# A change to a kernel

A Trainium2 kernel in raw Bass. Each change is traced through the code before it is run; then its result is given, and at the end why.

## The inputs

The reference program's inputs, by name, type and shape:

~~~text
x: float32 [12500, 32]
src: int32 [400000]
dst: int32 [400000]
edge_attr_4: float32 [400000, 4]
edge_attr_8: float32 [400000, 8]
L0_gnn_W1: float32 [8, 64]
L0_gnn_b1: float32 [64]
L0_gnn_W2: float32 [64, 64]
L0_gnn_b2: float32 [64]
L0_gnn_W3: float32 [64, 256]
L0_gnn_b3: float32 [256]
L0_gnn_Ws: float32 [8, 8]
L0_gnn_Wv: float32 [8, 8]
L1_gnn_attn_w: float32 [64]
~~~

## The kernel

This version passes the check below. Parts that the changes do not touch are left out, as marked.

~~~python
from contextlib import ExitStack
import concourse.bass as bass
from concourse import mybir
ALU = mybir.AluOpType
ACT = mybir.ActivationFunctionType
AX = mybir.AxisListType.X
F32 = mybir.dt.float32
I32 = mybir.dt.int32
P = 128
N, D = 12500, 32
E = 400000
T = E // P
MUL, NB, HR = 8, 8, 64
NTP = 4 * MUL * MUL
GT = 6
GC = GT * P
HC = GC // 2
SLOTS = 4
HALF = SLOTS // 2
ITERS = T // (GT * SLOTS)
CT = SLOTS * GT
PIECE = 8
LAST = ITERS * SLOTS
LAST_T = ITERS * CT
REST = T - LAST_T
XW = 3 * MUL + 3 * MUL
NC = 6
assert 0 < REST <= GT and ITERS % 2 == 0 and SLOTS % 2 == 0 and D // PIECE == SLOTS
NP_, NJ = 125, 100
FIRSTS = 800
ROW = E // FIRSTS
SEARCHES = 103
assert NP_ * NJ == N and NJ + 2 <= SEARCHES < ITERS and SEARCHES % 2 == 1
TW = D + 1
SW = D + 2
BT = 25
BLOCKS = T // BT
PAIRS = BLOCKS // 2
assert BLOCKS == 2 * PAIRS + 1
NBATCH = 4
BJ = NJ // NBATCH
SJ = 512 // D
TPAD = (ITERS + 1) * SLOTS * GT
SPAD = max(TPAD, (BLOCKS + 1) * BT)
ABSENT = 1 << 20
BLOCK_STEPS = 6
PART = 6
BIG = 1.0e30
EPS = 1e-5
def build(nc, x, x_wide, x_t, src, dst, dst_firsts, dst_edges, sh, radial_t, w1, b1, w2, b2, w3, b3, w_self,
          attn, base, nodes, out):
    dst_v = dst.rearrange("(p t) -> p t", p=P)
    dst_rows = dst.rearrange("(r c) -> r c", c=ROW)
    scan0 = nc.dram_tensor("scan0", (E, D), F32, kind="Internal").ap()
    scan1 = nc.dram_tensor("scan1", (E, SW), F32, kind="Internal").ap()
    table = nc.dram_tensor("table", (N, TW), F32, kind="Internal").ap()
    starts = nc.dram_tensor("starts", (E, 1), F32, kind="Internal").ap()
    scan0_v = scan0.rearrange("(p t) d -> p t d", p=P)
    scan1_v = scan1.rearrange("(p t) d -> p t d", p=P)
    starts_v = starts.rearrange("(p t) o -> p (t o)", p=P)
    table_v = table.rearrange("(p j) w -> p j w", p=NP_)
    out_v = out.rearrange("(p j) d -> p j d", p=NP_)
    with ExitStack() as ctx:
        def sb(name, shape, dt=F32):
            return ctx.enter_context(nc.sbuf_tensor(name, shape, dt))
        def pb(name, shape):
            return ctx.enter_context(nc.psum_tensor(name, shape, F32))
        def sem(name):
            return ctx.enter_context(nc.semaphore(name))
        w1s = sb("w1s", [2 * NB, P])
        b1s = sb("b1s", [P, 1])
        w2s = sb("w2s", [P, P])
        b2s = sb("b2s", [P, 1])
        w3s = sb("w3s", [P, NTP])
        wselfs = sb("wselfs", [D, D])
        attns = sb("attns", [P, 2 * D])
        bases = sb("bases", [P, 1])
        ident = sb("ident", [P, P])
        big = sb("big", [P, TPAD * 4])
        sh_v = big[:, :].rearrange("p (c k t) -> p c k t", k=4, t=CT)
        xts = big[0:D, 0:N].rearrange("d (j p) -> d j p", j=NJ)
        pen = big[:, 0:T]
        fill = big[:, T:2 * T]
        filled = big[:, 2 * T:3 * T]
        spare = big[:, 3 * T:4 * T]
        dstf = sb("dstf", [P, T])
        keep = sb("keep", [P, T])
        xs = sb("xs", [P, NJ, D])
        idx = sb("idx", [P, SLOTS, GT], I32)
        rad = sb("rad", [2 * NB, SLOTS, HC])
        rows = sb("rows", [P, SLOTS, GT, XW])
        hid1 = sb("hid1", [P, HC])
        hid2 = sb("hid2", [P, 2, GC])
        hv = sb("hv", [P, 2, HALF * GT, 3 * MUL])
        bprod = sb("bprod", [P, HALF * GT, 3, MUL])
        PA = GT * MUL * 3 * MUL
        prod_f = sb("prod", [P, 2 * 2 * PA])
        prod_a = [prod_f[:, 2 * i * PA:(2 * i + 1) * PA] for i in range(2)]
        prod_b = [prod_f[:, (2 * i + 1) * PA:(2 * i + 2) * PA] for i in range(2)]
        red = sb("red", [P, NC, MUL, CT])
        tmp = sb("tmp", [P, 3, MUL, CT])
        msgs_f = sb("msgs", [P, 120 * D])
        sums_f = sb("sums", [P, 120 * D])
        keep8 = sb("keep8", [P, 2, PIECE * CT])
        def msgs(m, tiles):
            return msgs_f[:, m * CT * D:m * CT * D + tiles * D].rearrange("p (d t) -> p d t", t=tiles)
        sums = [sums_f[:, i * CT * D:(i + 1) * CT * D].rearrange("p (t d) -> p t d", d=D) for i in range(2)]
        state = sb("state", [P, D])
        enter = sb("enter", [P, ITERS + 1])
        firsts = sb("firsts", [P, FIRSTS], I32)
        junk = sb("junk", [P, FIRSTS])
        nodes_s = sb("nodes_s", [P, SEARCHES + 1])
        firsts_less = sb("firsts_less", [P, SEARCHES + 1])
        junk_row = sb("junk_row", [P, ROW])
        half_firsts = sb("half_firsts", [P, 1])
        row_i = sb("row_i", [P, 1], I32)
        dst_row = sb("dst_row", [P, ROW], I32)
        rows_all = [sb(f"rows_all{i}", [P, NJ + 1]) for i in range(2)]
        cnt_all = sb("cnt_all", [P, SEARCHES])
        upto = [sb(f"upto{i}", [P, NJ + 1]) for i in range(2)]
        end_f = sb("end_f", [P, NJ])
        end_i = sb("end_i", [P, NJ], I32)
        start_i = sb("start_i", [P, NJ], I32)
        deg = sb("deg", [P, NJ])
        has = sb("has", [P, NJ])
        has_w = sb("has_w", [P, NJ])
        firsts_r = sb("firsts_r", [TW, P], I32)
        lasts_r = sb("lasts_r", [TW, P], I32)
        cont_r = sb("cont_r", [TW, P])
        chain_r = sb("chain_r", [TW, P])
        contpen_r = sb("contpen_r", [TW, P])
        chainpen_r = sb("chainpen_r", [TW, P])
# ... lines 133 to 145 left out
        q = [sb(f"q{i}", [P, BJ]) for i in range(6)]
        idx1 = sb("idx1", [P, 2, BT], I32)
        ring = prod_f[:, 0:2 * BT * TW].rearrange("p (k t w) -> p k t w", k=2, w=TW)
        score = sb("score", [P, 2, BT])
        diff = sb("diff", [P, 2, BT])
        got_f = [msgs_f[:, i * TW * BT:(i + 1) * TW * BT] for i in range(2)]
        got = [a.rearrange("p (f t) -> p f t", t=BT) for a in got_f]
        decay_f = msgs_f[:, 2 * TW * BT:3 * TW * BT]
        decay = decay_f.rearrange("p (f t) -> p f t", t=BT)
        enter1 = sb("enter1", [P, 1])
        run_at, run_size = 2 * BT * TW, 2 * (BT + 1) * SW
        run = prod_f[:, run_at:run_at + run_size].rearrange("p (k t w) -> p k t w", k=2, w=SW)
        hid = pb("hid", [P, 2, 512])
        tpw = [pb(f"tpw{i}", [P, 3 * 512]) for i in range(2)]
        def tpw_v(b):
            return tpw[b][:, 0:GT * NTP].rearrange("p (t c) -> p t c", t=GT)
        acc_f = [tpw[i][:, 0:TW * BT] for i in range(2)]
        acc = [a.rearrange("p (f t) -> p f t", t=BT) for a in acc_f]
        weights_in, w3_in, edges_in, x_in = sem("weights_in"), sem("w3_in"), sem("edges_in"), sem("x_in")
        cleared, w3_scaled, starts_zeroed = sem("cleared"), sem("w3_scaled"), sem("starts_zeroed")
# ... lines 166 to 170 left out
        layers_done, hid_ready = sem("layers_done"), sem("hid_ready")
        tpw_ready, tpw_used = sem("tpw_ready"), sem("tpw_used")
        hv_ready, bprod_ready, b_ready = sem("hv_ready"), sem("bprod_ready"), sem("b_ready")
        red_ready, scaled, msgs_ready = sem("red_ready"), sem("scaled"), sem("msgs_ready")
# ... lines 175 to 187 left out
        idx1_in = [sem(f"idx1_in{i}") for i in range(2)]
        ring_in = [sem(f"ring_in{i}") for i in range(2)]
        ring_used, block_step, exp_ready, row0_ready = sem("ring_used"), sem("block_step"), sem("exp_ready"), sem("row0_ready")
        run_ready, run_stored = sem("run_ready"), [sem(f"run_stored{i}") for i in range(2)]
# ... lines 192 to 195 left out
        def _(sp):
# ... lines 197 to 199 left out
            for k in range(2):
                sp.dma_start(idx1[:, k, :], src[:, k * BT:(k + 1) * BT]).then_inc(idx1_in[k], 16)
            sp.dma_start(rad[:, 0:HALF, :], radial_t[:, 0:HALF * HC]).then_inc(rad_in[0], 16)
            for half in range(2):
# ... lines 204 to 207 left out
            for half in range(2):
                units = slice(half * HR, (half + 1) * HR)
                sp.dma_start(w1s[half * NB:(half + 1) * NB, units], w1).then_inc(weights_in, 16)
                sp.dma_start(w2s[units, units], w2).then_inc(weights_in, 16)
            sp.dma_start(bases[:, :], base).then_inc(weights_in, 16)
            sp.dma_start(nodes_s[:, :], nodes).then_inc(weights_in, 16)
            sp.dma_start(firsts[:, :], dst_firsts.to_broadcast([P, FIRSTS])).then_inc(weights_in, 16)
            sp.wait_ge(cleared, 1)
            sp.dma_start(w3s[0:HR, :], w3).then_inc(w3_in, 16)
            sp.dma_start(w3s[HR:HR + 1, :], b3).then_inc(w3_in, 16)
            sp.wait_ge(cleared, 2)
            sp.dma_start(big[:, :], sh).then_inc(edges_in, 16)
            sp.dma_start(sums_f[:, 0:T].bitcast(I32), dst_v).then_inc(edges_in, 16)
            sp.dma_start(rad[:, HALF:SLOTS, :], radial_t[:, HALF * HC:SLOTS * HC]).then_inc(rad_in[1], 16)
            sp.dma_start(starts_v, msgs_f[:, 0:T]).then_inc(starts_zeroed, 16)
            sp.dma_start(firsts_r[:, :], dst_edges[0:1, :].to_broadcast([TW, P])).then_inc(edges_in, 16)
            sp.dma_start(lasts_r[:, :], dst_edges[1:2, :].to_broadcast([TW, P])).then_inc(edges_in, 16)
            sp.dma_start(wselfs[:, :], w_self).then_inc(x_in, 16)
            sp.dma_start(attns[:, :], attn.to_broadcast([P, 2 * D])).then_inc(x_in, 16)
            sp.dma_start(xs[0:NP_, :, :], x.rearrange("(p j) d -> p j d", p=NP_)).then_inc(x_in, 16)
            def refill(it):
                for h in range(2):
                    nxt = it * (SLOTS * GT) + (SLOTS + h * HALF) * GT
                    at = it * (SLOTS * HC) + (SLOTS + h * HALF) * HC
                    sp.wait_ge(rows_in[h], it * (16 * GT * HALF) + 16 * GT * HALF)
                    sp.dma_start(idx[:, h * HALF:(h + 1) * HALF, :],
                                 src[:, bass.ds(nxt, HALF * GT)]).then_inc(idx_in[h], 16)
                    sp.wait_ge(layers_done, it * SLOTS + (h + 1) * HALF)
                    sp.dma_start(rad[:, h * HALF:(h + 1) * HALF, :],
                                 radial_t[:, bass.ds(at, HALF * HC)]).then_inc(rad_in[h], 16)
            def store_sums(it, m):
                sp.wait_ge(sums_ready, it + 1)
                sp.dma_start(scan0_v[:, bass.ds(it * CT, CT), :], sums[m]).then_inc(sums_stored[m], 16)
            refill(0)
            with sp.Fori(0, ITERS // 2 - 1) as pair:
                for m in range(2):
                    refill(pair * 2 + m + 1)
                    store_sums(pair * 2 + m, m)
            refill(ITERS - 1)
            for m in range(2):
                store_sums(ITERS - 2 + m, m)
            sp.wait_ge(msgs_ready, ITERS + 1)
            sp.dma_start(xts, x_t).then_inc(x_t_in, 16)
            sp.wait_ge(sums_ready, ITERS + 1)
            sp.dma_start(scan0_v[:, LAST_T:T, :], sums[0][:, 0:REST, :]).then_inc(sums_stored[0], 16)
            for b in range(NBATCH):
                sp.wait_ge(h1_ready, b + 1)
                sp.dma_start(table_v[:, b * BJ:(b + 1) * BJ, :],
                             h1[0:NP_, b * BJ:(b + 1) * BJ, :]).then_inc(table_out, 16)
            sp.wait_ge(starts_out, 16 * NJ)
            sp.wait_ge(self_ready, -(-NJ // SJ))
            sp.dma_start(fill, starts_v).then_inc(fill_in, 16)
            def next_block(b, pair, k):
                sp.wait_ge(ring_in[k], pair * (16 * BT) + 16 * BT)
                sp.dma_start(idx1[:, k, :], src[:, bass.ds(b * BT + 2 * BT, BT)]).then_inc(idx1_in[k], 16)
            def store_block(b, k):
                sp.wait_ge(run_ready, b + 1)
                sp.dma_start(scan1_v[:, bass.ds(b * BT, BT), :], run[:, k, 1:BT + 1, :])\
                  .then_inc(run_stored[k], 16)
            with sp.Fori(0, PAIRS) as pair:
                for k in range(2):
                    next_block(pair * 2 + k, pair, k)
                    store_block(pair * 2 + k, k)
            store_block(BLOCKS - 1, 0)
            for b in range(NBATCH):
                sp.wait_ge(out_ready, b + 1)
                sp.dma_start(out_v[:, b * BJ:(b + 1) * BJ, :],
                             xs[0:NP_, b * BJ:(b + 1) * BJ, :]).then_inc(out_stored, 16)
            sp.wait_ge(out_stored, 16 * NBATCH)
            sp.wait_ge(idx_in[1], 16 * (ITERS + 1))
            sp.wait_ge(rad_in[1], 16 * (ITERS + 1))
            sp.wait_ge(idx1_in[1], 16 * (PAIRS + 1))
        @block.gpsimd
        def _(pool):
            def gather(dest, source, index):
                return pool.indirect_dma_start(out=dest, out_offset=None, in_=source,
                                               in_offset=bass.IndirectOffsetOnAxis(ap=index, axis=0))
            def scatter(dest, source, index):
                return pool.indirect_dma_start(out=dest, in_=source, in_offset=None,
                                               out_offset=bass.IndirectOffsetOnAxis(ap=index, axis=0),
                                               bounds_check=E - 1, oob_is_err=False)
            def gather_tiles(k):
                for t in range(GT):
                    gather(rows[:, k, t, :], x_wide[:, :], idx[:, k, t:t + 1]).then_inc(rows_in[k // HALF], 16)
            def gather_again(it, k):
                pool.wait_ge(tpw_used, it * SLOTS + k - 1)
                if k % HALF == 0:
                    pool.wait_ge(idx_in[k // HALF], it * 16 + 16)
                pool.nop(nofuse=True)
                gather_tiles(k)
            def gather_dst_row(it):
                pool.wait_ge(row_ready, it + 1)
                pool.nop(nofuse=True)
                gather(dst_row[:, :], dst_rows[:, :], row_i[:, :]).then_inc(dst_row_in, 16)
            def gather_block(b, pair, k):
                pool.wait_ge(ring_used, b + 1)
                pool.wait_ge(idx1_in[k], pair * 16 + 16)
                pool.nop(nofuse=True)
                for t in range(BT):
                    gather(ring[:, k, t, :], table[:, :], idx1[:, k, t:t + 1]).then_inc(ring_in[k], 16)
            def patch(scan, width, layer):
                gather(edge_row[:, 0:width], scan[:, :], first_i[:, :]).then_inc(edge_row_in, 16)
                pool.wait_ge(edge_new_ready, layer + 1)
                scatter(scan[:, :], edge_new[:, 0:width], first_i[:, :]).then_inc(edge_row_out, 16)
                pool.wait_ge(edge_row_out, 16 * (layer + 1))
            def gather_nodes(agg, scan, layer):
                for j in range(NJ):
                    gather(agg[:, j, :], scan[:, :], end_i[:, j:j + 1])\
                        .then_inc(batch_in[layer][j // BJ], 16)
            for k in range(SLOTS):
                if k % HALF == 0:
                    pool.wait_ge(idx_in[k // HALF], 16)
                gather_tiles(k)
            gather_dst_row(0)
            with pool.Fori(1, SEARCHES) as it:
                for k in range(SLOTS):
                    gather_again(it, k)
                gather_dst_row(it)
            with pool.Fori(SEARCHES, ITERS) as it:
                for k in range(SLOTS):
                    gather_again(it, k)
            gather_again(ITERS, 0)
            pool.memset(ident[:, :], 0.0).then_inc(ident_base, 1)
            pool.wait_ge(ident_base, 1)
            pool.affine_select(out=ident[:, :], in_=ident[:, :], compare_op=ALU.not_equal, fill=1.0,
                               base=0, pattern=[[-1, P]], channel_multiplier=1).then_inc(ident_ready, 1)
            pool.wait_ge(masks_ready, 1)
            pool.wait_ge(sums_stored[0], 16 * (ITERS // 2 + 2))
            pool.wait_ge(sums_stored[1], 16 * (ITERS // 2 + 1))
            patch(scan0, D, 0)
            pool.wait_ge(nodes_ready, 1)
            gather_nodes(agg0, scan0, 0)
            pool.wait_ge(starts_zeroed, 16)
            for j in range(NJ):
                if j % BJ == 0:
                    pool.wait_ge(h1_ready, j // BJ + 1)
                scatter(starts[:, :], tval[:, j:j + 1], start_i[:, j:j + 1]).then_inc(starts_out, 16)
            pool.wait_ge(table_out, 16 * NBATCH)
            with pool.Fori(0, PAIRS) as pair:
                for k in range(2):
                    gather_block(pair * 2 + k, pair, k)
            gather_block(BLOCKS - 1, PAIRS, 0)
            pool.wait_ge(run_stored[0], 16 * (PAIRS + 2))
            pool.wait_ge(run_stored[1], 16 * (PAIRS + 1))
            patch(scan1, SW, 1)
            gather_nodes(agg1, scan1, 1)
        @block.tensor
        def _(pe):
            def layer1(it, k):
                if k % HALF == 0:
                    pe.wait_ge(rad_in[k // HALF], it * 16 + 16)
                pe.matmul(hid[:, 0, 0:HC], w1s[:, :], rad[:, k, :], start=True, stop=True).then_inc(layers_done, 1)
            def layers(g, it, k):
                pe.wait_ge(hid_ready, g + 1)
                pe.matmul(hid[:, 1, 0:HC], w2s[:, :], hid1[:, :], start=True, stop=True)
                layer1((it + 1) if k == SLOTS - 1 else it, (k + 1) % SLOTS)
            def layer3(g, b):
                pe.wait_ge(tpw_used, g + 1)
                for t in range(GT):
                    at = t % 2 * HC + t // 2 * P
                    mm = pe.matmul(tpw_v(b)[:, t, :], hid2[:, b, at:at + P], w3s[:, :], start=True, stop=True)
                mm.then_inc(tpw_ready, 1)
            pe.wait_ge(weights_in, 16 * 11)
            pe.wait_ge(w3_scaled, 1)
            layer1(0, 0)
            layers(0, 0, 0)
            layers(1, 0, 1)
            with pe.Fori(0, ITERS) as it:
                for k in range(SLOTS):
                    g = it * SLOTS + k
                    layer3(g, k % 2)
                    layers(g + 2, it + 1 if k + 2 >= SLOTS else it, (k + 2) % SLOTS)
            layer3(LAST, 0)
            turns = [0]
            def turn(out_ap, in_ap, size):
                turns[0] += 1
                pe.wait_ge(to_pe, turns[0])
                pe.transpose(out_ap, in_ap, ident[0:size, 0:size]).then_inc(from_pe, 1)
# ... lines 386 to 389 left out
            pe.wait_ge(x_in, 16 * 3)
            pe.wait_ge(tpw_used, LAST + 3)
            for j in range(NJ):
                bank, at = j // SJ, j % SJ
                bank_ap = hid[:, 0, :] if bank == 6 else tpw[bank // 3][:, (bank % 3) * 512:(bank % 3 + 1) * 512]
                mm = pe.matmul(bank_ap[0:NP_, at * D:(at + 1) * D], xts[:, j, :], wselfs[:, :],
                               start=True, stop=True)
                if at == SJ - 1 or j == NJ - 1:
                    mm.then_inc(self_ready, 1)
# ... lines 399 to 405 left out
        def _(act):
            def silu1():
                return act.activation(hid1[:, :], hid[:, 0, 0:HC], ACT.Silu, bias=b1s[:, :])
            def hidden(g, b):
                act.wait_ge(layers_done, g + 2)
                for half in range(2):
                    units = slice(half * HR, (half + 1) * HR)
                    act.activation(hid2[0:HR, b, half * HC:(half + 1) * HC], hid[units, 1, 0:HC], ACT.Silu,
                                   bias=b2s[units, :])
                silu1().then_inc(hid_ready, 1)
            def spread_hv(n, it, h, count=HALF):
                slots, tiles = slice(h * HALF, h * HALF + count), count * GT
                act.wait_ge(rows_in[h], it * (16 * GT * HALF) + 16 * tiles)
                act.activation(hv[:, h, 0:tiles, :], rows[:, slots, :, 3 * MUL:].rearrange("p k t c -> p (k t) c"),
                               ACT.Copy).then_inc(hv_ready, 1)
            def count_firsts(it):
                act.activation(junk[:, :], firsts[:, :], ACT.Sign, bias=nodes_s[:, bass.ds(it + 1, 1)], scale=-1.0,
                               accum_out=firsts_less[:, bass.ds(it + 1, 1)]).then_inc(firsts_counted, 1)
            def choose_row(it):
                act.wait_ge(firsts_counted, it + 1)
                act.nop(nofuse=True)
                act.activation(row_i[:, :], firsts_less[:, bass.ds(it, 1)], ACT.Relu, bias=half_firsts[:, :],
                               scale=0.5).then_inc(row_ready, 1)
            def count_row(it):
                act.wait_ge(dst_row_in, it * 16 + 16)
                act.nop(nofuse=True)
                act.activation(junk_row[:, :], dst_row[:, :], ACT.Sign, bias=nodes_s[:, bass.ds(it, 1)], scale=-1.0,
                               accum_out=cnt_all[:, bass.ds(it, 1)]).then_inc(row_counted, 1)
            def search(it, k):
                if k == 0:
                    count_firsts(it)
                if k == 2:
                    count_row(it)
                if k == 3:
                    choose_row(it + 1)
            act.wait_ge(weights_in, 16 * 11)
            act.wait_ge(cleared, 3)
            def spread_keep(it, m, tiles):
                act.activation(keep8[:, m, 0:PIECE * tiles].rearrange("p (f t) -> p f t", t=tiles),
                               keep[:, bass.ds(it * CT, tiles)].unsqueeze(1).to_broadcast([P, PIECE, tiles]),
                               ACT.Copy).then_inc(keep8_ready, 1)
            def collect(it, m, before, tiles):
                act.wait_ge(scanned, it + 2)
                act.wait_ge(sums_stored[m], before * 16 + 16)
                act.activation(sums[m][:, 0:tiles, :], msgs(m, tiles).rearrange("p d t -> p t d"), ACT.Copy)\
                   .then_inc(sums_ready, 1)
            def iteration(it, m, before, searching, ahead=HALF):
                for k in range(SLOTS):
                    g = it * SLOTS + k
                    hidden(g + 2, k % 2)
                    if k % HALF == HALF - 1:
# ... lines 457 to 460 left out
                    if searching:
                        search(it, k)
                    if k == SLOTS - 1 and before is not None:
                        collect(it - 1, 1 - m, before, CT)
            act.wait_ge(layers_done, 1)
# ... lines 466 to 470 left out
            choose_row(0)
            iteration(0, 0, None, True)
            with act.Fori(0, SEARCHES // 2) as pair:
                iteration(pair * 2 + 1, 1, pair, True)
                iteration(pair * 2 + 2, 0, pair, True)
            with act.Fori(SEARCHES // 2, ITERS // 2 - 1) as pair:
                iteration(pair * 2 + 1, 1, pair, False)
                iteration(pair * 2 + 2, 0, pair, False)
            iteration(ITERS - 1, 1, ITERS // 2 - 1, False, 1)
            collect(ITERS - 1, 1, ITERS // 2 - 1, CT)
            spread_keep(ITERS, 0, REST)
            collect(ITERS, 0, ITERS // 2, REST)
            turns = [0]
            def apply(out_ap, in_ap, function):
                turns[0] += 1
                act.wait_ge(to_act, turns[0])
                act.activation(out_ap, in_ap, function).then_inc(from_act, 1)
            for b in range(NBATCH):
                apply(q[3][0:NP_, :], q[2][0:NP_, :], ACT.Sqrt)
            def exponents(b, k):
                act.wait_ge(block_step, b * BLOCK_STEPS + 6)
                act.activation(acc[k][:, D, :], diff[:, 1, :], ACT.Exp).then_inc(exp_ready, 1)
                act.activation(enter1[:, :], diff[:, 0, 0:1], ACT.Exp)
                act.activation(decay[:, :, 1:], diff[:, 0, 1:].unsqueeze(1).to_broadcast([P, TW, BT - 1]), ACT.Exp)\
                   .then_inc(decay_ready, 1)
            def rows_out(b, k):
                act.wait_ge(scanned1, b + 1)
                act.activation(run[:, k, 1:, 0:TW], got[k].rearrange("p f t -> p t f"), ACT.Copy)\
                   .then_inc(run_ready, 1)
            with act.Fori(0, PAIRS) as pair:
                for k in range(2):
                    exponents(pair * 2 + k, k)
                    rows_out(pair * 2 + k, k)
            exponents(BLOCKS - 1, 0)
            rows_out(BLOCKS - 1, 0)
            apply(cr[3][:, :], cr[3][:, :], ACT.Exp)
            apply(cr[4][:, :], cr[4][:, :], ACT.Exp)
# ... lines 508 to 511 left out
        def _(dve):
            done = [0]
            def link(ins):
                done[0] += 1
                ins.then_inc(vec_step, 1)
                dve.wait_ge(vec_step, done[0])
            asked = {"pe": 0, "act": 0}
            def turned(n=1):
                asked["pe"] += n
                dve.wait_ge(from_pe, asked["pe"])
            def applied(n=1):
                asked["act"] += n
                dve.wait_ge(from_act, asked["act"])
# ... lines 525 to 532 left out
            dve.sem_inc(firsts_counted, 1)
            dve.sem_inc(tpw_used, 2)
            for m in range(2):
                dve.sem_inc(sums_stored[m], 16)
# ... lines 537 to 550 left out
            def bsum(n, it, h, count=HALF):
                tiles = count * GT
                sh1 = sh_v[:, bass.ds(it, 1), 1:4, h * HALF * GT:h * HALF * GT + tiles]
                dve.wait_ge(hv_ready, n + 1)
                dve.tensor_tensor(
                    bprod[:, 0:tiles, :, :], hv[:, h, 0:tiles, :].rearrange("p t (i u) -> p t i u", i=3),
                    sh1.rearrange("p o i t -> p (o t) i").unsqueeze(3).to_broadcast([P, tiles, 3, MUL]),
                    ALU.mult).then_inc(bprod_ready, 1)
            def bsum_end(n, h, count=HALF):
                slots, tiles = slice(h * HALF, h * HALF + count), count * GT
                dve.wait_ge(bprod_ready, n + 1)
                dve.tensor_reduce(rows[:, slots, :, 0:MUL].rearrange("p k t u -> p (k t) u"),
                                  bprod[:, 0:tiles, :, :].rearrange("p t i u -> p t u i"), AX, ALU.add)\
                   .then_inc(b_ready, 1)
            def products(g, k, b, n):
                w = tpw_v(b)
                if k % HALF == 0:
                    dve.wait_ge(b_ready, n + 1)
                dve.wait_ge(tpw_ready, g + 1)
                dve.tensor_tensor(
                    prod_a[b].rearrange("p (t w u) -> p t w u", t=GT, w=MUL),
# ... lines 572 to 574 left out
                dve.tensor_tensor(
# ... lines 576 to 579 left out
                    .to_broadcast([P, GT, 3, MUL, MUL]),
                    ALU.mult).then_inc(tpw_used, 1)
            def reduce(g, k):
                tiles = slice(k * GT, (k + 1) * GT)
                dve.wait_ge(tpw_used, g + 3)
                dve.tensor_reduce(red[:, 0:3, :, tiles].rearrange("p c w t -> p t w c"),
                                  prod_a[k % 2].rearrange("p (t w c u) -> p t w c u", t=GT, w=MUL, c=3), AX, ALU.add)
                return dve.tensor_reduce(red[:, 3:NC, :, tiles].rearrange("p i w t -> p t (i w)"),
                                         prod_b[k % 2].rearrange("p (t i u) -> p t i u", t=GT, u=MUL), AX, ALU.add)
# ... lines 589 to 604 left out
            def carry_in(it, m, tiles):
                first = msgs(m, tiles)[:, :, 0]
                dve.wait_ge(msgs_ready, it + 1)
                dve.wait_ge(scanned, it + 1)
                dve.scalar_tensor_tensor(out=first, in0=msgs(1 - m, CT)[:, :, CT - 1],
                                         scalar=enter[:, bass.ds(it, 1)], in1=first,
                                         op0=ALU.mult, op1=ALU.add).then_inc(entered, 1)
            def scan(it, m, part, tiles):
                piece = msgs_f[:, m * CT * D + part * PIECE * tiles:m * CT * D + (part + 1) * PIECE * tiles]
                if part == 0:
                    dve.wait_ge(entered, it + 1)
                    dve.wait_ge(keep8_ready, it + 1)
                ins = dve.tensor_tensor_scan(piece, keep8[:, m, 0:PIECE * tiles], piece, 0.0, ALU.mult, ALU.add)
                if (part + 1) * PIECE == D:
                    ins.then_inc(scanned, 1)
            def groups(it, m, behind, ahead=HALF):
                for k in range(SLOTS):
                    g = it * SLOTS + k
                    h = k // HALF
                    products(g, k, k % 2, it * 2 + h)
# ... lines 625 to 631 left out
                    if behind is not None:
                        scan(behind, 1 - m, k, CT)
                    if k == SLOTS - 1:
                        red_k.then_inc(red_ready, 1)
                        messages(it, m, CT)
# ... lines 637 to 639 left out
            groups(0, 0, None)
            with dve.Fori(0, ITERS // 2 - 1) as pair:
                groups(pair * 2 + 1, 1, pair * 2)
                groups(pair * 2 + 2, 0, pair * 2 + 1)
            groups(ITERS - 1, 1, ITERS - 2, 1)
            products(LAST, 0, 0, 2 * ITERS)
# ... lines 646 to 661 left out
            link(dve.tensor_tensor(chain_r[:, :], firsts_r[:, :], lasts_r[:, :], ALU.is_equal))
            link(dve.tensor_tensor(chain_r[:, :], chain_r[:, :], cont_r[:, :], ALU.mult))
            dve.tensor_scalar(contpen_r[:, :], cont_r[:, :], BIG, -BIG, ALU.mult, ALU.add)
            link(dve.tensor_scalar(chainpen_r[:, :], chain_r[:, :], BIG, -BIG, ALU.mult, ALU.add))
            link(dve.tensor_scalar(msgs_f[:, 0:T], dstf[:, :], dstf[:, 0:1], 0.0, ALU.is_equal, ALU.add,
                                   accum_out=fcount[:, :]))
            dve.scalar_tensor_tensor(out=first_i[:, :], in0=fcount[:, :], scalar=-1.0, in1=bases[:, 0:1],
                                     op0=ALU.add, op1=ALU.add).then_inc(masks_ready, 1)
            def carry_sums(width):
                turned()
                link(dve.tensor_copy(cr[0][0:width, :], hid[0:width, 1, 0:P]))
                link(dve.tensor_tensor_scan(cr[1][0:width, :], chain_r[0:width, :], cr[0][0:width, :],
                                            0.0, ALU.mult, ALU.add))
                link(dve.memset(cr[2][0:width, 0:1], 0.0))
                link(dve.tensor_tensor(cr[2][0:width, 1:P], cr[1][0:width, 0:P - 1],
                                       cont_r[0:width, 1:P], ALU.mult))
                dve.sem_inc(to_pe, 1)
                turned()
            carry_sums(D)
            dve.wait_ge(edge_row_in, 16)
            dve.tensor_tensor(edge_new[:, 0:D], edge_row[:, 0:D], hid[:, 1, 0:D], ALU.add)\
               .then_inc(edge_new_ready, 1)
            dve.wait_ge(row_counted, SEARCHES)
            link(dve.tensor_scalar(upto[0][:, :], cnt_all[:, 1:NJ + 2], 0.5, ROW / 2.0, ALU.mult, ALU.add))
            link(dve.tensor_scalar(rows_all[0][:, :], firsts_less[:, 1:NJ + 2], 0.5, FIRSTS / 2.0 - 1.0,
                                   ALU.mult, ALU.add))
            link(dve.tensor_scalar(rows_all[1][:, :], rows_all[0][:, :], 0.0, None, ALU.max))
            link(dve.scalar_tensor_tensor(out=upto[1][:, :], in0=rows_all[1][:, :], scalar=float(ROW),
                                          in1=upto[0][:, :], op0=ALU.mult, op1=ALU.add))
            link(dve.tensor_scalar(end_i[:, :], upto[1][:, 1:], -1.0, 0.0, ALU.add, ALU.max))
            dve.sem_inc(nodes_ready, 1)
            link(dve.tensor_tensor(deg[:, :], upto[1][:, 1:], upto[1][:, 0:NJ], ALU.subtract))
            link(dve.tensor_scalar(has[:, :], deg[:, :], 1.0, None, ALU.min))
            link(dve.tensor_scalar(has_w[:, :], has[:, :], 1.0 / 16.0, None, ALU.mult))
            link(dve.tensor_scalar(end_f[:, :], has[:, :], -float(ABSENT), float(ABSENT), ALU.mult, ALU.add))
            link(dve.tensor_tensor(start_i[:, :], upto[1][:, 0:NJ], end_f[:, :], ALU.add))
            link(dve.memset(tval[:, :], 0.0))
            dve.wait_ge(x_in, 16 * 3)
            for bank in range(-(-NJ // SJ)):
                dve.wait_ge(self_ready, bank + 1)
                cols = min(SJ, NJ - bank * SJ)
                bank_ap = hid[:, 0, :] if bank == 6 else tpw[bank // 3][:, (bank % 3) * 512:(bank % 3 + 1) * 512]
                part = xs[0:NP_, bank * SJ:bank * SJ + cols, :].rearrange("p j d -> p (j d)")
                last = dve.scalar_tensor_tensor(out=part, in0=bank_ap[0:NP_, 0:cols * D],
                                                scalar=1.0 / MUL ** 0.5, in1=part,
                                                op0=ALU.mult, op1=ALU.add)
            link(last)
            link(dve.tensor_scalar(pen, keep[:, :], BIG, -BIG, ALU.mult, ALU.add))
            def bc(a):
                return a.unsqueeze(2).to_broadcast([NP_, BJ, D])
            vv = [a[0:NP_, :, :] for a in v]
            qq = [a[0:NP_, :] for a in q]
            def layernorm(dest):
                link(dve.tensor_reduce(qq[0], vv[1], AX, ALU.add))
                link(dve.tensor_scalar(qq[1], qq[0], 1.0 / D, None, ALU.mult))
                link(dve.tensor_tensor(vv[0], vv[1], bc(qq[1]), ALU.subtract))
                link(dve.tensor_tensor(vv[2], vv[0], vv[0], ALU.mult))
                link(dve.tensor_reduce(qq[0], vv[2], AX, ALU.add))
                link(dve.tensor_scalar(qq[2], qq[0], 1.0 / D, EPS, ALU.mult, ALU.add))
                dve.sem_inc(to_act, 1)
                applied()
                link(dve.reciprocal(qq[4], qq[3]))
                return dve.tensor_tensor(dest, vv[0], bc(qq[4]), ALU.mult)
            for b in range(NBATCH):
                js = slice(b * BJ, (b + 1) * BJ)
                dve.wait_ge(batch_in[0][b], 16 * BJ)
                link(dve.tensor_tensor(vv[0], agg0[0:NP_, js, :], bc(has_w[0:NP_, js]), ALU.mult))
                link(dve.tensor_tensor(vv[1], vv[0], xs[0:NP_, js, :], ALU.add))
                link(layernorm(h1[0:NP_, js, 0:D]))
                for a, dest in ((0, h1[0:NP_, js, D:TW].rearrange("p j o -> p (j o)")), (1, tval[0:NP_, js])):
                    link(dve.tensor_tensor(
                        vv[2], h1[0:NP_, js, 0:D],
                        attns[0:NP_, a * D:(a + 1) * D].unsqueeze(1).to_broadcast([NP_, BJ, D]), ALU.mult))
                    link(dve.tensor_reduce(dest, vv[2], AX, ALU.add))
                dve.sem_inc(h1_ready, 1)
            dve.wait_ge(fill_in, 16)
            link(dve.tensor_tensor_scan(filled, keep[:, :], fill, 0.0, ALU.mult, ALU.add))
            dve.sem_inc(to_pe, 1)
            carry_sums(1)
            link(dve.tensor_copy(carry[:, 0, 0:1], hid[:, 1, 0:1]))
            link(dve.tensor_scalar(spare, dstf[:, :], dstf[:, 0:1], carry[:, 0, 0:1], ALU.is_equal, ALU.mult))
            link(dve.tensor_tensor(filled, filled, spare, ALU.add))
            link(dve.memset(msgs_f[:, 0:3 * TW * BT], 0.0))
            link(dve.memset(run[:, 0, 0, SW - 1:SW], -BIG))
            dve.sem_inc(row0_ready, 1)
            def softmax_block(b, pair, k):
                n = b * BLOCK_STEPS
                edges = bass.ds(b * BT, BT)
                top = run[:, k, :, SW - 1]
                dve.wait_ge(ring_in[k], pair * (16 * BT) + 16 * BT)
                dve.tensor_tensor(score[:, 0, :], ring[:, k, :, D], filled[:, edges], ALU.add)\
                   .then_inc(block_step, 1)
                dve.wait_ge(block_step, n + 1)
                dve.scalar_tensor_tensor(out=score[:, 1, :], in0=score[:, 0, :], scalar=0.01,
                                         in1=score[:, 0, :], op0=ALU.mult, op1=ALU.max)\
                   .then_inc(block_step, 1)
                dve.wait_ge(block_step, n + 2)
                dve.wait_ge(run_stored[k], pair * 16 + 16)
                dve.wait_ge(row0_ready, b + 1)
                dve.tensor_tensor_scan(top[:, 1:], pen[:, edges], score[:, 1, :], top[:, 0:1],
                                       ALU.add, ALU.max).then_inc(block_step, 1)
                dve.wait_ge(block_step, n + 3)
                dve.tensor_tensor(diff[:, 0, :], top[:, 0:BT], pen[:, edges], ALU.add)\
                   .then_inc(block_step, 1)
                dve.tensor_tensor(diff[:, 1, :], score[:, 1, :], top[:, 1:], ALU.subtract)\
                   .then_inc(block_step, 1)
                dve.wait_ge(block_step, n + 4)
                dve.tensor_tensor(diff[:, 0, :], diff[:, 0, :], top[:, 1:], ALU.subtract)\
                   .then_inc(block_step, 1)
                dve.wait_ge(exp_ready, b + 1)
                for f in range(0, D, MUL):
                    ins = dve.tensor_tensor(acc[k][:, f:f + MUL, :].rearrange("p f t -> p t f"),
                                            acc[k][:, D, :].unsqueeze(2).to_broadcast([P, BT, MUL]),
                                            ring[:, k, :, f:f + MUL], ALU.mult)
                ins.then_inc(ring_used, 1)
                dve.tensor_copy(run[:, 1 - k, 0, SW - 1:SW], run[:, k, BT, SW - 1:SW]).then_inc(row0_ready, 1)
                dve.wait_ge(ring_used, b + 3)
                dve.wait_ge(decay_ready, b + 1)
                first = acc[k][:, :, 0]
                dve.scalar_tensor_tensor(out=first, in0=got[1 - k][:, :, BT - 1], scalar=enter1[:, :], in1=first,
                                         op0=ALU.mult, op1=ALU.add).then_inc(added, 1)
                dve.wait_ge(added, b + 1)
                for f in range(0, TW, PART):
                    part = slice(f * BT, min(f + PART, TW) * BT)
                    ins = dve.tensor_tensor_scan(got_f[k][:, part], decay_f[:, part], acc_f[k][:, part], 0.0,
                                                 ALU.mult, ALU.add)
                ins.then_inc(scanned1, 1)
            with dve.Fori(0, PAIRS) as pair:
                for k in range(2):
                    softmax_block(pair * 2 + k, pair, k)
            softmax_block(BLOCKS - 1, PAIRS, 0)
            dve.wait_ge(row0_ready, BLOCKS + 1)
            dve.wait_ge(scanned1, BLOCKS)
            dve.wait_ge(run_ready, BLOCKS)
            dve.tensor_copy(ends[:, 0, :], got[0][:, :, BT - 1])
            link(dve.tensor_copy(ends[:, 1, :], run[:, 1, 0, SW - 1:SW].to_broadcast([P, TW])))
            dve.sem_inc(to_pe, 2)
            turned(2)
            val, mx, cum, old, new, tot = (a[:, :] for a in cr)
            link(dve.tensor_copy(mx, hid[0:TW, 1, P:2 * P]))
            link(dve.tensor_copy(val, hid[0:TW, 1, 0:P]))
            link(dve.tensor_tensor_scan(cum, chainpen_r[:, :], mx, -BIG, ALU.add, ALU.max))
            link(dve.memset(old[:, 0:1], -BIG))
            link(dve.tensor_tensor(old[:, 1:P], cum[:, 0:P - 1], chainpen_r[:, 1:P], ALU.add))
            link(dve.tensor_tensor(old, old, cum, ALU.subtract))
            link(dve.tensor_tensor(new, mx, cum, ALU.subtract))
            dve.sem_inc(to_act, 2)
            applied(2)
            link(dve.tensor_tensor(tot, new, val, ALU.mult))
            link(dve.tensor_tensor_scan(val, old, tot, 0.0, ALU.mult, ALU.add))
            link(dve.memset(tot[:, 0:1], 0.0))
            link(dve.memset(new[:, 0:1], -BIG))
            link(dve.tensor_tensor(tot[:, 1:P], val[:, 0:P - 1], cont_r[:, 1:P], ALU.mult))
            link(dve.tensor_tensor(new[:, 1:P], cum[:, 0:P - 1], contpen_r[:, 1:P], ALU.add))
            dve.sem_inc(to_pe, 2)
            turned(2)
            link(dve.tensor_copy(carry[:, 0, :], hid[:, 1, 0:TW]))
            link(dve.tensor_copy(carry[:, 1, :], hid[:, 1, P:P + TW]))
            dve.wait_ge(edge_row_in, 32)
            dve.wait_ge(edge_row_out, 16)
            link(dve.tensor_tensor(pm[:, 0:1], edge_row[:, SW - 1:SW], carry[:, 1, 0:1], ALU.max))
            link(dve.tensor_tensor(pm[:, 1:2], edge_row[:, SW - 1:SW], pm[:, 0:1], ALU.subtract))
            link(dve.tensor_tensor(pm[:, 2:3], carry[:, 1, 0:1], pm[:, 0:1], ALU.subtract))
            dve.sem_inc(to_act, 1)
            applied()
            link(dve.tensor_scalar(edge_new[:, 0:TW], edge_row[:, 0:TW], pm[:, 1:2], None, ALU.mult))
            dve.tensor_copy(edge_new[:, SW - 1:SW], pm[:, 0:1])
            dve.scalar_tensor_tensor(out=edge_new[:, 0:TW], in0=carry[:, 0, :], scalar=pm[:, 2:3],
                                     in1=edge_new[:, 0:TW], op0=ALU.mult, op1=ALU.add)\
               .then_inc(edge_new_ready, 1)
            for b in range(NBATCH):
                js = slice(b * BJ, (b + 1) * BJ)
                dve.wait_ge(batch_in[1][b], 16 * BJ)
                link(dve.reciprocal(qq[4], agg1[0:NP_, js, D:TW].rearrange("p j o -> p (j o)")))
                link(dve.tensor_tensor(qq[5], qq[4], has[0:NP_, js], ALU.mult))
                link(dve.tensor_tensor(vv[0], agg1[0:NP_, js, 0:D], bc(qq[5]), ALU.mult))
                link(dve.tensor_tensor(vv[1], vv[0], h1[0:NP_, js, 0:D], ALU.add))
                layernorm(xs[0:NP_, js, :]).then_inc(out_ready, 1)
                dve.wait_ge(out_ready, b + 1)
def kernel(**inputs):
    import numpy as np
    import concourse.bacc as bacc
    from concourse.bass_utils import run_bass_kernel_spmd
    get = {k: np.asarray(a) for k, a in inputs.items()}
    def features(a):
        return np.concatenate([a[..., 0:MUL]] + [a[..., MUL + i::3] for i in range(3)], axis=-1)
    x, src, dst = features(get["x"]), get["src"], get["dst"]
    src_t = np.zeros((P, SPAD), src.dtype)
    src_t[:, 0:T] = src.reshape(P, T)
    radial = np.zeros((NB, TPAD, P), get["edge_attr_8"].dtype)
    radial[:, 0:T, :] = get["edge_attr_8"].reshape(P, T, NB).transpose(2, 1, 0)
    radial_t = radial.reshape(NB, TPAD // GT, GT // 2, 2, P).transpose(3, 0, 1, 2, 4)
    sh = np.zeros((P, TPAD, 4), get["edge_attr_4"].dtype)
    sh[:, 0:T, :] = get["edge_attr_4"].reshape(P, T, 4)
    x_wide = np.concatenate([np.zeros_like(x[:, 0:MUL]), x[:, 0:MUL], x], axis=1)
    def columns(w):
        w = w.reshape(-1, 4, MUL, MUL).transpose(0, 1, 3, 2)
        first = np.stack([w[:, 1], w[:, 2], w[:, 0]], axis=2)
        parts = [a.reshape(a.shape[0], -1) for a in (first, w[:, 3])]
        return np.concatenate(parts, axis=1)
    w_self = np.zeros((D, D), get["L0_gnn_Ws"].dtype)
    w_self[0:MUL, 0:MUL] = get["L0_gnn_Ws"]
    for i in range(3):
        at = slice(MUL + i * MUL, MUL + (i + 1) * MUL)
        w_self[at, at] = get["L0_gnn_Wv"]
    base = np.array([[p * T] for p in range(P)], np.float32)
    nodes = np.array([[p * NJ - 0.5 + j for j in range(-1, SEARCHES)] for p in range(P)], np.float32)
    edges = dst.reshape(P, T)
    arrays = dict(
        x=x, x_wide=x_wide, x_t=x.reshape(NP_, NJ, D).transpose(2, 1, 0), src=src_t, dst=dst,
        dst_firsts=dst.reshape(FIRSTS, ROW)[:, 0].reshape(1, FIRSTS),
        dst_edges=np.stack([edges[:, 0], edges[:, T - 1]]),
        sh=sh.reshape(P, TPAD // CT, CT, 4).transpose(0, 1, 3, 2).reshape(P, 4 * TPAD), radial_t=radial_t.reshape(2 * NB, TPAD // GT * HC),
        w1=get["L0_gnn_W1"], b1=get["L0_gnn_b1"].reshape(HR, 1), w2=get["L0_gnn_W2"],
        b2=get["L0_gnn_b2"].reshape(HR, 1), w3=columns(get["L0_gnn_W3"]),
        b3=columns(get["L0_gnn_b3"].reshape(1, NTP)), w_self=w_self,
        attn=features(get["L1_gnn_attn_w"].reshape(2, D)).reshape(1, 2 * D), base=base, nodes=nodes)
    arrays = {f"in_{k}": np.ascontiguousarray(a) for k, a in arrays.items()}
    nc = bacc.Bacc("TRN2", target_bir_lowering=False, num_devices=1)
    args = [nc.dram_tensor(k, a.shape, mybir.dt.from_np(a.dtype), kind="ExternalInput").ap()
            for k, a in arrays.items()]
    args.append(nc.dram_tensor("out_nodes", (N, D), F32, kind="ExternalOutput").ap())
# ... lines 884 to 889 left out
~~~

## The check

Each version is built for the chip and then run in the instruction-level simulator with its race detector on. The run must end, and the outputs must be finite and agree with the reference within bounds. A version can fail by a data race, a semaphore race, a deadlock, NaN or inf, wrong values, a read of memory that it has not written, or a refusal by the build. The simulator fills memory that was never written with NaN and refuses most reads of bytes that still belong to an earlier tile. The race detector takes semaphore waits and drains, with what follows from them, as order. Queue order serves between TensorE's matmuls and transposes, except in the row-tile case below; on another engine it does not order a compute instruction's write after an earlier compute instruction's read, whatever the distance. It also counts as data races, when nothing orders them, two engines on one PSUM bank and 32-partition quadrant, reads included; two matmuls from different row tiles of one tiling mode into one bank and quadrant; and two Pool instructions in which different Q7 cores both read or both write the same 16 partitions, the cores being counted from each operand's start partition. A wait on an engine's compute instruction covers its earlier compute instructions. Most reads of SBUF or PSUM bytes last written under another tensor's name are refused, padding included.

## Change 1, to the kernel above

~~~diff
--- before.py
+++ after.py
@@ -44,6 +44,7 @@
 SPAD = max(TPAD, (BLOCKS + 1) * BT)
 ABSENT = 1 << 20
 BLOCK_STEPS = 6
+PACE = 3
 PART = 6
 BIG = 1.0e30
 EPS = 1e-5
@@ -744,7 +745,7 @@
             link(dve.memset(msgs_f[:, 0:3 * TW * BT], 0.0))
             link(dve.memset(run[:, 0, 0, SW - 1:SW], -BIG))
             dve.sem_inc(row0_ready, 1)
-            def softmax_block(b, pair, k):
+            def softmax_block(b, pair, k, following=True):
                 n = b * BLOCK_STEPS
                 edges = bass.ds(b * BT, BT)
                 top = run[:, k, :, SW - 1]
@@ -768,8 +769,12 @@
                 dve.wait_ge(block_step, n + 4)
                 dve.tensor_tensor(diff[:, 0, :], diff[:, 0, :], top[:, 1:], ALU.subtract)\
                    .then_inc(block_step, 1)
+                def beside(tile):
+                    if following:
+                        dve.wait_ge(ring_in[1 - k], (pair + k) * (16 * BT) + 16 * tile)
                 dve.wait_ge(exp_ready, b + 1)
                 for f in range(0, D, MUL):
+                    beside(PACE + f // MUL)
                     ins = dve.tensor_tensor(acc[k][:, f:f + MUL, :].rearrange("p f t -> p t f"),
                                             acc[k][:, D, :].unsqueeze(2).to_broadcast([P, BT, MUL]),
                                             ring[:, k, :, f:f + MUL], ALU.mult)
@@ -782,6 +787,7 @@
                                          op0=ALU.mult, op1=ALU.add).then_inc(added, 1)
                 dve.wait_ge(added, b + 1)
                 for f in range(0, TW, PART):
+                    beside(PACE + D // MUL + 1 + f // PART)
                     part = slice(f * BT, min(f + PART, TW) * BT)
                     ins = dve.tensor_tensor_scan(got_f[k][:, part], decay_f[:, part], acc_f[k][:, part], 0.0,
                                                  ALU.mult, ALU.add)
@@ -789,7 +795,7 @@
             with dve.Fori(0, PAIRS) as pair:
                 for k in range(2):
                     softmax_block(pair * 2 + k, pair, k)
-            softmax_block(BLOCKS - 1, PAIRS, 0)
+            softmax_block(BLOCKS - 1, PAIRS, 0, following=False)
             dve.wait_ge(row0_ready, BLOCKS + 1)
             dve.wait_ge(scanned1, BLOCKS)
             dve.wait_ge(run_ready, BLOCKS)
~~~

### Trace

1. The hunks, in order.
 - `PACE = 3` is a new constant.
 - `softmax_block` gains `following=True`.
 - `beside(tile)` is a new helper: a DVE wait on `ring_in[1 - k]` at `(pair + k) * (16 * BT) + 16 * tile`.
 - `beside(PACE + f // MUL)` stands before each of the four `acc` products.
 - `beside(PACE + D // MUL + 1 + f // PART)` stands before each `got_f` scan piece.
 - The last call passes `following=False`.
 No buffer, bank, shape or operand changes. The only semaphore touched is `ring_in`, and it is only waited on.

2. Sizes. T = 3125, BT = 25, BLOCKS = 125, PAIRS = 62. A block adds 25 gathers of 16, so 400, to its `ring_in[k]`. The product loop has f = 0, 8, 16, 24, giving tiles 3, 4, 5, 6. The scan loop has f = 0, 6, ..., 30, giving tiles 8 to 13. All are below 25, so no wait asks for more than the following block supplies.

3. Does the base name the right block? For pair 0, k = 0 (block 0), the wait is on `ring_in[1]` at 0 + 48 up to 208, which belongs to block 1. For pair 0, k = 1 (block 1), it is on `ring_in[0]` at 400 + 48 up to 608. Block 0 supplied the first 400, so this is block 2. In a middle trip, pair 30, k = 1 (block 61), the base is 31 * 400 = 12400 on `ring_in[0]`, and block 62 has pair 31. In the last looped trip, pair 61, k = 1 (block 123), the base is 24800 on `ring_in[0]`, supplied by `gather_block(BLOCKS - 1, PAIRS, 0)`. Block 124 has no successor and `following=False` removes the wait. The bases are right.

4. Can DVE in block b wait for a gather that itself needs block b? The Pool line is `pool.wait_ge(ring_used, b + 1)`, so the gathers of block b+1 need `ring_used` at b+2. DVE's own `dve.wait_ge(ring_used, b + 3)` right after block b's increment implies a seed of 2, although the seeding line is left out. The value b+2 is then reached after block b-1, before the new waits of block b. For block 1, the seed is enough.

5. The index side: block b+1 needs `idx1_in[1 - k]`, loaded by `next_block(b - 1)`, after the full `ring_in` count of block b-1. SP reaches it after `store_block(b - 2)`, which needs `run_ready` at b-1. ACT gives that from the scans of block b-2. None of these needs the rest of block b, so no cycle forms. For blocks 0 and 1 the indices come from SP's opening loads.

6. Does a data order depend on the new waits? The products read `ring[:, k]`, covered by the full wait `pair * (16 * BT) + 16 * BT` at the head of the block. The next block takes its own full wait before reading `ring[:, 1 - k]`. All earlier waits remain, so no data race is introduced and the values stay the same.

7. Which increments can meet a new wait? Pool issues `for t in range(BT): gather(ring[:, k, t, :], ...).then_inc(ring_in[k], 16)`, 25 DMAs with no wait between them, all on one semaphore. The wait at 48 stands while all 25 may be in flight. The Trainium skill's page on DMA states that completion is not FIFO per issuing engine, and that two in-flight DMAs sharing a semaphore can fill a lower count between them. So 48 can be reached by gathers 0, 1, 2, by 5, 9, 20, or by single engine counts of many gathers. No line orders gather 3 after the DVE wait at 48. That is a wait that different increments can meet.

8. Do the other printed multi-DMA waits have this form? The head wait takes all 25 of a block, and the next gathers on that slot are held by `ring_used`. `rows_in[h]` is awaited at all 12 of a half, or at all 6 in the tail. `batch_in` has one semaphore per batch and is awaited at `16 * BJ`; `starts_out` is awaited at `16 * NJ`. Each is a complete sum that only one set of increments can form. The new thresholds of 3 to 6 and 8 to 13 gathers out of 25 are partial sums, a new kind here.

9. Could an earlier wait make these partial sums settled? DVE knows `ring_in[1 - k]` only up to the base, from the previous block's head wait. Nothing between there and `beside` covers the successor's gathers. The question stays open against the change, from block 0 onward.

10. Weighing. Counts, bases, deadlock and data order all hold. The riskiest addition is the first `beside(3)` in block 0, waiting for 48 on `ring_in[1]` with 25 unordered gathers outstanding. It is harmless to values, but it matches the semaphore race of the check on any schedule where the gathers are in flight together. The forecast is a semaphore race. What remains in doubt is whether the detector treats gathers of one Pool queue as finishing in order.

Verdict before the run: it fails with a semaphore race (chance of passing: 24 in 100).

### Result

The version failed with a semaphore race.

~~~text
SemaphoreRace: DVE (I-3095) waits for semaphore $166 ring_in1 >= 48, which can be met by Pool (I-1311) (incremented it to 16), Pool (I-1314) (incremented it to 32), Pool (I-1317) (incremented it to 48) and also by Pool (I-1353) (incremented it to 240), Pool (I-1356) (incremented it to 256), Pool (I-1359) (incremented it to 272): on hardware the wait may pass after either.
~~~

## Trying a fix

Step 7 found it: `beside(PACE)` in DVE (I-3095) awaits 48 on `ring_in1`. Pool's increments to 16, 32 and 48, or those to 240, 256 and 272, can supply it. Each awaited group of gathers needs its own semaphore; the other nine thresholds share the slip.

~~~diff
--- before.py
+++ after.py
@@ -47,4 +47,8 @@
 PACE = 3
 PART = 6
+RING_ENDS = [PACE + i for i in range(D // MUL)]
+RING_ENDS += [PACE + D // MUL + 1 + i for i in range(-(-TW // PART))] + [BT]
+RING_SIZES = [b - a for a, b in zip([0] + RING_ENDS[:-1], RING_ENDS)]
+assert min(RING_SIZES) > 0 and sum(RING_SIZES) == BT
 BIG = 1.0e30
 EPS = 1e-5
@@ -188,5 +192,11 @@
         fill_in, out_ready, out_stored = sem("fill_in"), sem("out_ready"), sem("out_stored")
         idx1_in = [sem(f"idx1_in{i}") for i in range(2)]
-        ring_in = [sem(f"ring_in{i}") for i in range(2)]
+        ring_in = [[sem(f"ring_in{i}_{c}") for c in range(len(RING_SIZES))] for i in range(2)]
+        def wait_ring_part(engine, k, pair, part):
+            count = 16 * RING_SIZES[part]
+            engine.wait_ge(ring_in[k][part], pair * count + count)
+        def wait_ring(engine, k, pair):
+            for part in range(len(RING_SIZES)):
+                wait_ring_part(engine, k, pair, part)
         ring_used, block_step, exp_ready, row0_ready = sem("ring_used"), sem("block_step"), sem("exp_ready"), sem("row0_ready")
         run_ready, run_stored = sem("run_ready"), [sem(f"run_stored{i}") for i in range(2)]
@@ -260,5 +270,5 @@
             sp.dma_start(fill, starts_v).then_inc(fill_in, 16)
             def next_block(b, pair, k):
-                sp.wait_ge(ring_in[k], pair * (16 * BT) + 16 * BT)
+                wait_ring(sp, k, pair)
                 sp.dma_start(idx1[:, k, :], src[:, bass.ds(b * BT + 2 * BT, BT)]).then_inc(idx1_in[k], 16)
             def store_block(b, k):
@@ -306,5 +316,6 @@
                 pool.nop(nofuse=True)
                 for t in range(BT):
-                    gather(ring[:, k, t, :], table[:, :], idx1[:, k, t:t + 1]).then_inc(ring_in[k], 16)
+                    part = sum(t >= end for end in RING_ENDS)
+                    gather(ring[:, k, t, :], table[:, :], idx1[:, k, t:t + 1]).then_inc(ring_in[k][part], 16)
             def patch(scan, width, layer):
                 gather(edge_row[:, 0:width], scan[:, :], first_i[:, :]).then_inc(edge_row_in, 16)
@@ -750,5 +761,5 @@
                 edges = bass.ds(b * BT, BT)
                 top = run[:, k, :, SW - 1]
-                dve.wait_ge(ring_in[k], pair * (16 * BT) + 16 * BT)
+                wait_ring(dve, k, pair)
                 dve.tensor_tensor(score[:, 0, :], ring[:, k, :, D], filled[:, edges], ALU.add)\
                    .then_inc(block_step, 1)
@@ -770,10 +781,10 @@
                 dve.tensor_tensor(diff[:, 0, :], diff[:, 0, :], top[:, 1:], ALU.subtract)\
                    .then_inc(block_step, 1)
-                def beside(tile):
+                def beside(part):
                     if following:
-                        dve.wait_ge(ring_in[1 - k], (pair + k) * (16 * BT) + 16 * tile)
+                        wait_ring_part(dve, 1 - k, pair + k, part)
                 dve.wait_ge(exp_ready, b + 1)
                 for f in range(0, D, MUL):
-                    beside(PACE + f // MUL)
+                    beside(f // MUL)
                     ins = dve.tensor_tensor(acc[k][:, f:f + MUL, :].rearrange("p f t -> p t f"),
                                             acc[k][:, D, :].unsqueeze(2).to_broadcast([P, BT, MUL]),
@@ -788,5 +799,5 @@
                 dve.wait_ge(added, b + 1)
                 for f in range(0, TW, PART):
-                    beside(PACE + D // MUL + 1 + f // PART)
+                    beside(D // MUL + f // PART)
                     part = slice(f * BT, min(f + PART, TW) * BT)
                     ins = dve.tensor_tensor_scan(got_f[k][:, part], decay_f[:, part], acc_f[k][:, part], 0.0,
~~~

Each slot's 25 gathers fall into groups of 3, 1, 1, 1, 2, 1, 1, 1, 1, 1 and 12. Every wait now takes all increments of its group so far, and `ring_used` holds back the next ones. SP and the DVE head wait cover all 11 groups, so data order and progress stay. The risk is 20 more semaphores beside those of the left-out lines, or a left-out use of `ring_in`; both look small. Chance of passing: 86 in 100.

The patched version passed the check.

The run bears out the cause and shows that the build takes the 20 added semaphores; the patched version was not run on a chip. The patch cures the fault: each `beside` wait now names particular gathers, at the same ten places, and the pacing is kept. It gives up the single count per slot: SP and DVE's head wait each make 11 waits where one stood. No further place needs mending.

## Why change 1 failed

The deciding rule is stated by the message: a wait for a count must not be open to different increments. The Trainium skill's DMA page supports it, since DMAs need not complete in issue order. Before the change, every wait on `ring_in[k]` took a whole batch, `pair * (16 * BT) + 16 * BT`, and `ring_used` held back the slot's next batch.

On a chip an early pass would change only timing. The failing version keeps that full wait before every `ring` read, and nothing is read on the strength of the partial wait. Only the checker objects; no chip run is shown.

The trace in hindsight. The forecast before the run was right. Step 7 decided it, and steps 8 and 9 hold as well: they set the partial sums apart from the complete ones and found no earlier cover. Step 4 inferred the `ring_used` seed of 2 from the printed wait at `b + 3`, since the seeding line is left out; the verdict did not rest on it. The result settles the doubt of step 10: the detector does not take gathers of one Pool queue as finishing in order. The patched version keeps the waits of DVE for the next block's gathers and passes, which agrees with steps 4 and 5 that they close no cycle. Its pass also agrees with step 6 that the values stay within bounds. No second fault showed.

To carry over. When a wait is added on a semaphore that several in-flight DMAs share, check that each increment it does not count is ordered after the wait, or after the increments that it counts. A partial sum that leaves out an increment with neither order is a semaphore race, even if the wait serves only for pacing and guards no data. Where a wait for part of a batch of unordered DMAs is wanted, one cure is to give that part its own semaphore and wait for its full sum.
